# A change to a kernel

A Trainium2 kernel in raw Bass. Each change is traced through the code before it is run; then its result is given, and at the end why.

## The inputs

From the reference program:

~~~python
kernel_name = 'mk_perceiver_d2_seqx_r4_c8f04e'
~~~

The reference program's inputs, by name, type and shape:

~~~text
x: float32 [2, 256, 256]
ctx_1024: float32 [2, 4096, 256]
mask_1x1xSxS2_ik0: int32 [1, 1, 256, 4096]
L0_attn_W_DQ: float32 [256, 32]
L0_attn_b_DQ: float32 [32]
L0_attn_W_UQ: float32 [32, 1024]
L0_attn_b_UQ: float32 [1024]
L0_attn_W_DKV: float32 [256, 32]
L0_attn_b_DKV: float32 [32]
L0_attn_W_UK: float32 [32, 1024]
L0_attn_b_UK: float32 [1024]
L0_attn_W_UV: float32 [32, 1024]
L0_attn_b_UV: float32 [1024]
L0_attn_W_QR: float32 [32, 256]
L0_attn_b_QR: float32 [256]
L0_attn_W_KR: float32 [256, 32]
L0_attn_b_KR: float32 [32]
L0_attn_W_O: float32 [1024, 256]
L0_attn_b_O: float32 [256]
L0_ffn_gate_w: float32 [8, 256]
L0_ffn_we_gate: float32 [8, 256, 688]
L0_ffn_we_up: float32 [8, 256, 688]
L0_ffn_we_down: float32 [8, 688, 256]
L0_ffn_sw_gate: float32 [256, 688]
L0_ffn_sw_up: float32 [256, 688]
L0_ffn_sw_down: float32 [688, 256]
L1_xattn_w_out: float32 [256, 256]
L1_xattn_b_out: float32 [256]
L1_attn_Wq: float32 [256, 256]
L1_attn_bq: float32 [256]
L1_attn_Wk: float32 [256, 256]
L1_attn_bk: float32 [256]
L1_attn_Wv: float32 [256, 256]
L1_attn_bv: float32 [256]
L1_ffn_sim_matrix: float32 [256, 16]
L1_ffn_gates: float32 [16]
L1_ffn_q_proj: float32 [16, 256, 64]
L1_ffn_k_proj: float32 [16, 256, 64]
L1_ffn_v_proj: float32 [16, 256, 64]
L1_ffn_o_proj: float32 [16, 64, 256]
~~~

## The kernel

This version passes the check below. Parts that the changes do not touch are left out, as marked.

~~~python
from contextlib import ExitStack
import numpy as np
import concourse.bass as bass
from concourse import mybir
ALU = mybir.AluOpType
ACT = mybir.ActivationFunctionType
AX = mybir.AxisListType
F32 = mybir.dt.float32
BF16 = mybir.dt.bfloat16
I32 = mybir.dt.int32
P = 128
B, S, D = 2, 256, 256
T = B * S
TT = T // P
DC = D // P
CTX = 4096
QT = S // P
CH = 512
NCH = B * CTX // CH
SLOTS1 = 4
TURNS1 = NCH // SLOTS1
TPB = TURNS1 // B
H2, DK, DCQ, DR = 8, 128, 32, 32
UNITS2 = H2 * B
E3, F3, TOP = 8, 688, 2
FT = (F3 + P - 1) // P
FLAST = F3 - (FT - 1) * P
H4, DH4 = 16, 16
U4 = B * H4
TERMS = 6
KROWS = TERMS * DH4
KALL = KROWS + 2
GROUPS = 8
KT4 = CTX // P
RING = 4
MAXES = 2 * GROUPS
AHEAD = 4
LAG = 1
PROBS = 4
MASKED = -float((np.float32(1e20).view(np.uint32) & np.uint32(0xFFFF0000)).view(np.float32))
K_PARTS = (0, 0, 0, 1, 1, 2)
Q_PARTS = (0, 1, 2, 0, 1, 0)
NF = D // 2 + 1
E6, HD6 = 16, 64
QKV = 3 * HD6
DEEP6 = (4, 5, 6, 7, 3, 0, 1)
N_CONST = 4
N_W2 = 15
N_W5 = 9
N_W6 = 7
EPS = 1e-5
SCALE2 = float((DK + DR) ** -0.5)
SCALE4 = float(D) ** -0.5
SCALE6 = float(HD6) ** -0.5
class Arena:
    def __init__(self, tensor):
        self.t, self.at = tensor, 0
    def take(self, shape, dt=F32, parts=(0, P), at=None):
        if at is not None:
            self.at = at
        size = 2 if dt == BF16 else 4
        n = int(np.prod(shape)) * size
        n = (n + 3) // 4 * 4
        v = self.t[parts[0]:parts[1], self.at // 4:(self.at + n) // 4]
        self.at += n
        assert self.at <= self.t.shape[1] * 4, (self.at, self.t.shape)
        if dt != F32:
            v = v.bitcast(dt)
        if len(shape) == 1:
            return v
        names = "abcd"[:len(shape)]
        return v.rearrange(f"p ({' '.join(names)}) -> p {' '.join(names)}",
                           **dict(zip(names[1:], shape[1:])))
class Link:
    def __init__(self, eng, sem):
        self.eng, self.sem, self.base, self.k = eng, sem, 0, 0
    def __call__(self, ins):
        self.k += 1
        ins.then_inc(self.sem, 1)
        self.eng.wait_ge(self.sem, self.base + self.k)
    def loop(self, i, per):
        self.start, self.per = self.base + self.k, per
        self.base, self.k = self.start + i * per, 0
    def end(self, turns):
        assert self.k == self.per, (self.k, self.per)
        self.base, self.k = self.start + turns * self.per, 0
def build(nc, a, out):
    ctx = ExitStack()
    with ctx:
        def sb(name, shape, dt=F32):
            return ctx.enter_context(nc.sbuf_tensor(name, shape, dt))
        def sem(name):
            return ctx.enter_context(nc.semaphore(name))
        keys_dram = nc.dram_tensor("keys_split", (3, B * D, CTX), BF16, kind="Internal").ap()
        bank = ctx.enter_context(nc.psum_tensor("bank", [P, 8, 512], F32))
# ... lines 96 to 99 left out
        identb = sb("identb", [P, P], BF16)
# ... lines 101 to 116 left out
        red = sb("red", [P, 6, TT])
        weight = sb("weight", [P, TT, 16])
        small = sb("small", [P, 8])
        square6 = sb("square6", [P, TT + E6])
        root6 = sb("root6", [P, TT + E6])
        half = sb("half", [P, TT + E6])
        woutT = sb("woutT", [P, DC, D])
        A1 = Arena(sb("region1", [P, 16384]))
        A2 = Arena(sb("region2", [P, 12288]))
        A3 = Arena(sb("region3", [P, 16384]))
        ctx_in = [A2.take([4, D], at=0 if s == 0 else None) for s in range(SLOTS1)]
        ctxT = [A2.take([DC, CH]) for s in range(2)]
        geluT = [A2.take([2, S]) for s in range(2)]
        split = [A2.take([3, DC, CH], BF16) for s in range(2)]
        rest = [A2.take([DC, CH]) for s in range(2)]
        maskN = A3.take([QT, CTX], BF16, at=0)
        maskT = A3.take([KT4, S], BF16)
        mask_raw = A3.take([QT, CTX], I32)
        summer = sb("summer", [P, DH4 + 1])
        v2 = A1.take([TT, H2 * DK], at=0)
        oT2 = A1.take([H2, T])
        up = A1.take([2, H2 * DK])
        bv2 = A1.take([H2 * DK])
        bo2 = A1.take([D])
        wdown = A1.take([DC, 96])
        downT = A1.take([T])
        qT2 = [A1.take([T]) for s in range(2)]
        kT2 = [A1.take([T]) for s in range(2)]
        wo2 = A3.take([H2, D], at=32768)
        qrT2 = [A3.take([T]) for s in range(2)]
        p2 = [A3.take([QT, S]) for s in range(2)]
        pT2 = [A3.take([2, S]) for s in range(2)]
        sm2 = [A3.take([5, QT]) for s in range(2)]
        w3 = []
        A2.at = 0
        for s in range(2):
            w3.append((A2.take([DC, F3]), A2.take([DC, F3]), A2.take([FT, D])))
        silu = [A2.take([T]) for s in range(2)]
        hid = [A2.take([T]) for s in range(2)]
        ctx_nat = A1.take([KT4, B * D], at=0)
        qT4 = A3.take([U4, S], BF16, at=32768)
        slab = [A3.take([CTX], BF16), A3.take([CTX], BF16), A2.take([CTX], BF16, at=0), A2.take([CTX], BF16)]
        vaug = [A2.take([KT4, 32]) for s in range(2)]
        at = A2.at
        q_rows = A2.take([TT, H4, KROWS], BF16)
        q_rest = A2.take([TT, D])
        prob4 = [A2.take([4, S], at=at if s == 0 else None) for s in range(PROBS)]
# ... lines 164 to 207 left out
        ln_var, ln_rstd, xn_ready, xnT_psum, xnT_ready = (
            sem("ln_var"), sem("ln_rstd"), sem("xn_ready"), sem("xnT_psum"), sem("xnT_ready"))
        mask_ready, maskT_psum, maskT_ready = sem("mask_ready"), sem("maskT_psum"), sem("maskT_ready")
        ctx_loaded = [sem(f"ctx_loaded{s}") for s in range(SLOTS1)]
        ctxT_psum, ctxT_ready = sem("ctxT_psum"), sem("ctxT_ready")
# ... lines 213 to 216 left out
        down_psum, down_ready = sem("down_psum"), sem("down_ready")
        v2_psum, v2_ready = sem("v2_psum"), sem("v2_ready")
        proj2_psum, proj2_ready = sem("proj2_psum"), sem("proj2_ready")
        score2, nmax2, exp2, norm2 = sem("score2"), sem("nmax2"), sem("exp2"), sem("norm2")
        pT2_psum, pT2_ready = sem("pT2_psum"), sem("pT2_ready")
        o2_psum, o2_ready, y2_psum = sem("o2_psum"), sem("o2_ready"), sem("y2_psum")
        high_ready, mid_ready, low_ready = sem("high_ready"), sem("mid_ready"), sem("low_ready")
        v_blank = sem("v_blank")
        logit3_psum, slab_ones, o4_unit = sem("logit3_psum"), sem("slab_ones"), sem("o4_unit")
        in_w3 = [sem(f"in_w3_{s}") for s in range(2)]
        logit3, exp3 = sem("logit3"), sem("exp3")
        gate_psum, up_psum, silu_ready, hid_ready, hid_used = (
            sem("gate_psum"), sem("up_psum"), sem("silu_ready"), sem("hid_ready"), sem("hid_used"))
        y3_psum, y3_added = sem("y3_psum"), sem("y3_added")
        in_ctx, in_wout = sem("in_ctx"), sem("in_wout")
        q_rows_ready, qT_psum, qT_ready = sem("q_rows_ready"), sem("qT_psum"), sem("qT_ready")
        slab_loaded = [sem(f"slab_loaded{s}") for s in range(RING)]
        v_ready = sem("v_ready")
        summer_ready = sem("summer_ready")
        score4, exp4_ready = sem("score4"), sem("exp4_ready")
        max_psum, max_taken, negmax_ready, negT_psum, negT_ready = (
            sem("max_psum"), sem("max_taken"), sem("negmax_ready"), sem("negT_psum"), sem("negT_ready"))
        pv_psum, pv_copied, oT_psum, oT_used = (
            sem("pv_psum"), sem("pv_copied"), sem("oT_psum"), sem("oT_used"))
        o4_ready, o4T_psum, o4T_ready, y4_psum = (
            sem("o4_ready"), sem("o4T_psum"), sem("o4T_ready"), sem("y4_psum"))
        wout_psum, wout_ready = sem("wout_psum"), sem("wout_ready")
        in_w5, fold_psum, fold_ready = sem("in_w5"), sem("fold_psum"), sem("fold_ready")
        spec_psum, spec_ready, mag_ready, root_ready = (
            sem("spec_psum"), sem("spec_ready"), sem("mag_ready"), sem("root_ready"))
        z_ready, sum_psum, o5_ready, o5T_psum, o5T_ready, y5_psum = (
            sem("z_ready"), sem("sum_psum"), sem("o5_ready"), sem("o5T_psum"), sem("o5T_ready"), sem("y5_psum"))
        in_w6, sim_sq, logit6_psum, norm6_psum, gate_exp = (
            sem("in_w6"), sem("sim_sq"), sem("logit6_psum"), sem("norm6_psum"), sem("gate_exp"))
        pow_arg, pow_ready, exp6w_arg, exp6w = sem("pow_arg"), sem("pow_ready"), sem("exp6w_arg"), sem("exp6w")
        proj6, proj6_used, qk6_psum, qk6_ready = sem("proj6"), sem("proj6_used"), sem("qk6_psum"), sem("qk6_ready")
        qkv_ready, score6, nmax6, exp6, norm6 = (
# ... lines 254 to 259 left out
        def bf16_bank(n):
            return bank[:, n, :].bitcast(BF16)
        def cols(t, start, n=P):
            return slice(start, start + n)
        @block.sync
        def _(sp):
# ... lines 266 to 270 left out
            def load_chunk(s, c):
                sp.dma_start(ctx_in[s], chunks[bass.ds(c, 1)].rearrange("o p t d -> p (o t) d"))\
                  .then_inc(ctx_loaded[s], 16)
# ... lines 274 to 277 left out
            for c in range(DC):
                sp.dma_start(gate3[:, c, :], a["L0_ffn_gate_w"][:, c * P:(c + 1) * P].rearrange("e p -> p e"),
                             allow_slow_non_contiguous=True)\
                  .then_inc(in_gate3, 16)
            for n, name in enumerate(("DQ", "DKV", "KR")):
                sp.dma_start(bdown[32 * n:32 * n + 32, :], a["L0_attn_b_" + name].rearrange("(p o) -> p o", o=1),
                             allow_slow_non_contiguous=True)\
                  .then_inc(in_w2, 16)
                sp.dma_start(wdown[:, :, 32 * n:32 * n + 32],
                             a["L0_attn_W_" + name].rearrange("(c p) n -> p c n", p=P)).then_inc(in_w2, 16)
            sp.dma_start(bq2[:, :], a["L0_attn_b_UQ"].rearrange("(h p) -> p h", p=P), allow_slow_non_contiguous=True).then_inc(in_w2, 16)
            sp.dma_start(bk2[:, :], a["L0_attn_b_UK"].rearrange("(h p) -> p h", p=P), allow_slow_non_contiguous=True).then_inc(in_w2, 16)
            sp.dma_start(bqr2[64:96, :], a["L0_attn_b_QR"].rearrange("(h p) -> p h", p=DR), allow_slow_non_contiguous=True).then_inc(in_w2, 16)
            sp.dma_start(up[0:32, 0, :], a["L0_attn_W_UQ"]).then_inc(in_w2, 16)
            sp.dma_start(up[0:32, 1, 0:H2 * DR], a["L0_attn_W_QR"]).then_inc(in_w2, 16)
            sp.dma_start(up[32:64, 0, :], a["L0_attn_W_UK"]).then_inc(in_w2, 16)
            sp.dma_start(up[32:64, 1, :], a["L0_attn_W_UV"]).then_inc(in_w2, 16)
            sp.dma_start(bv2, a["L0_attn_b_UV"].partition_broadcast(P)).then_inc(in_w2, 16)
            sp.dma_start(bo2, a["L0_attn_b_O"].partition_broadcast(P)).then_inc(in_w2, 16)
            sp.dma_start(wout[:, :, :], a["L1_xattn_w_out"].rearrange("(c p) n -> p c n", p=P)).then_inc(in_wout, 16)
            with sp.Fori(0, TURNS1 - 1) as i:
                for s in range(SLOTS1):
                    sp.wait_ge(out1_pair, 2 * SLOTS1 * i + 2 * s + 2)
                    load_chunk(s, SLOTS1 * i + s + SLOTS1)
            sp.wait_ge(mask_ready, QT)
            sp.dma_start(wo2, a["L0_attn_W_O"].rearrange("(h p) n -> p h n", p=P)).then_inc(in_wo2, 16)
            def load_expert(s, gate, upw, down):
                g, u, d = w3[s]
                sp.dma_start(g, gate.rearrange("(c p) n -> p c n", p=P)).then_inc(in_w3[s], 16)
                sp.dma_start(u, upw.rearrange("(c p) n -> p c n", p=P)).then_inc(in_w3[s], 16)
                sp.dma_start(d[:, 0:FT - 1, :], down[0:(FT - 1) * P, :].rearrange("(c p) n -> p c n", p=P))\
                  .then_inc(in_w3[s], 16)
                sp.dma_start(d[0:FLAST, FT - 1, :], down[(FT - 1) * P:F3, :]).then_inc(in_w3[s], 16)
            def routed(e):
                return [a[n][bass.ds(e, 1)].rearrange("o a b -> (o a) b")
                        for n in ("L0_ffn_we_gate", "L0_ffn_we_up", "L0_ffn_we_down")]
            for s in range(2):
                sp.wait_ge(stored[s], 48 * NCH // 2)
            sp.wait_ge(x_added1, TURNS1 + 1)
            load_expert(0, a["L0_ffn_sw_gate"], a["L0_ffn_sw_up"], a["L0_ffn_sw_down"])
            load_expert(1, *routed(0))
            sp.wait_ge(xn_ready, 3)
            for b in range(B):
                sp.dma_start(ctx_nat[:, :, b * D:(b + 1) * D],
                             a["ctx_1024"][b].rearrange("(t p) d -> p t d", p=P)).then_inc(in_ctx, 16)
            def load_slab(s, u):
                for n, part in enumerate(K_PARTS):
                    sp.dma_start(slab[s][n * DH4:(n + 1) * DH4, :],
                                 keys_dram[part, bass.ds(u * DH4, DH4), :]).then_inc(slab_loaded[s], 16)
            for s in range(2):
                load_slab(s, s)
# ... lines 329 to 339 left out
            with sp.Fori(0, U4 // RING - 1) as i:
                for s in range(RING):
                    sp.wait_ge(score4, GROUPS * RING * i + GROUPS * (s + 1))
                    load_slab(s, RING * i + s + RING)
            sp.wait_ge(v_ready, U4)
            sp.dma_start(sim6, a["L1_ffn_sim_matrix"].rearrange("(c p) e -> p c e", p=P)).then_inc(in_gate6, 16)
            sp.dma_start(gates6, a["L1_ffn_gates"].partition_broadcast(P)).then_inc(in_gate6, 16)
            sp.wait_ge(score4, GROUPS * U4)
            sp.wait_ge(max_taken, MAXES * U4)
            for n, name in enumerate("kvq"):
                sp.dma_start(w5[:, n, :, :], a["L1_attn_W" + name].rearrange("(c p) n -> p c n", p=P)).then_inc(in_w5, 16)
                sp.dma_start(b5[:, n, :], a["L1_attn_b" + name].rearrange("(c p) -> p c", p=P), allow_slow_non_contiguous=True).then_inc(in_w5, 16)
            sp.dma_start(dft, a["c_dft"].rearrange("(c p) n -> p c n", p=P)).then_inc(in_w5, 16)
            sp.dma_start(idft, a["c_idft"][0:D, :].rearrange("(c p) n -> p c n", p=P)).then_inc(in_w5, 16)
# ... lines 354 to 365 left out
        def _(pool):
            link = Link(pool, pool_link)
            nc.gpsimd.memset(minus_half[:, :], -0.5).then_inc(setup, 1)
            nc.gpsimd.memset(half[:, :], 0.5).then_inc(setup, 1)
            nc.gpsimd.memset(ones[:, :], 1.0).then_inc(setup, 1)
            pool.wait_ge(setup, 3)
            def inverse_root(n):
                pool.wait_ge(ln_var, n + 1)
                nc.gpsimd.tensor_tensor(out=rstd[:, :], in0=var_eps[:, :], in1=minus_half[:, :], op=ALU.pow)\
                  .then_inc(ln_rstd, 1)
            def carry_wait():
                nc.gpsimd.tensor_tensor(out=small[0:1, 3:4], in0=half[0:1, 0:1], in1=half[0:1, 0:1], op=ALU.add)
            inverse_root(0)
            with pool.Fori(0, B) as b:
                with pool.Fori(0, NCH // B // 2) as j:
                    for s in range(2):
                        pool.wait_ge(low_ready, b * (NCH // B) + 2 * j + s + 1)
                        for part in range(3):
                            pool.dma_start(
                                keys_dram[part, bass.ds(b * D, D), bass.ds((2 * j + s) * CH, CH)]
                                .rearrange("(c p) f -> p c f", p=P),
                                split[s][:, part, :, :]).then_inc(stored[s], 16)
            def slab_rows_of_ones(slots):
                for s in slots:
                    nc.gpsimd.memset(slab[s][KROWS:KALL, :], 1.0).then_inc(slab_ones, 1)
                    pool.wait_ge(slab_ones, s + 1)
            inverse_root(1)
            inverse_root(2)
            pool.wait_ge(xn_ready, 3)
            slab_rows_of_ones(range(2))
            inverse_root(3)
            pool.wait_ge(v_blank, 1)
            pool.wait_ge(in_ctx, 32)
            for u in range(2):
                nc.gpsimd.tensor_copy(vaug[u][:, :, 0:DH4], ctx_nat[:, :, u * DH4:(u + 1) * DH4])\
                  .then_inc(v_ready, 1)
            pool.wait_ge(v_ready, 2)
            slab_rows_of_ones(range(2, RING))
            def next_values(s, u):
                pool.wait_ge(v_ready, u + 1)
                pool.wait_ge(pv_psum, u)
                carry_wait()
                nc.gpsimd.tensor_copy(vaug[(s + 1) % 2][:, :, 0:DH4], ctx_nat[:, :, bass.ds((u + 1) * DH4, DH4)])\
                  .then_inc(v_ready, 1)
            for s in range(1, RING):
                next_values(s, s)
            with pool.Fori(1, U4 // RING - 1) as i:
                for s in range(RING):
                    next_values(s, RING * i + s)
            for s in range(RING - 1):
                next_values(s, U4 - RING + s)
            inverse_root(4)
            pool.wait_ge(pow_arg, 1)
            nc.gpsimd.tensor_tensor(out=root6[:, TT:], in0=square6[:, TT:], in1=half[:, TT:], op=ALU.pow)\
              .then_inc(pow_ready, 1)
            inverse_root(5)
            pool.wait_ge(pow_arg, 2)
            nc.gpsimd.tensor_tensor(out=root6[:, 0:TT], in0=square6[:, 0:TT], in1=half[:, 0:TT], op=ALU.pow)\
              .then_inc(pow_ready, 1)
        @block.scalar
        def _(act):
            def norm_out(n):
                act.wait_ge(xnT_psum, n + 1)
                nc.scalar.activation(xnT[:, :, :], bank[:, 0:2, :], ACT.Copy).then_inc(xnT_ready, 1)
            norm_out(0)
            def ctxT_out(s, c):
                act.wait_ge(ctxT_psum, c + 1)
                act.wait_ge(rest_ready, c)
                nc.scalar.activation(ctxT[s % 2], bank[:, 6 * (s % 2):6 * (s % 2) + 2, :], ACT.Copy)\
                  .then_inc(ctxT_ready, 1)
            def turn1(i, more):
                for s in range(SLOTS1):
                    c = SLOTS1 * i + s
                    for p in range(2):
                        act.wait_ge(h1_ready, 2 * c + p + 1)
                        nc.scalar.activation(geluT[p].rearrange("p a b -> p (a b)"), bank[:, 2 + p, :],
                                             ACT.Gelu_apprx_tanh).then_inc(gelu_ready, 1)
                    if more or s < SLOTS1 - 1:
                        ctxT_out(s + 1, c + 1)
                    act.wait_ge(rest_ready, c + 2)
                    nc.scalar.activation(split[s % 2][:, 1, :, :], rest[s % 2], ACT.Copy).then_inc(mid_ready, 1)
# ... lines 447 to 451 left out
            for g in range(GROUPS * 2):
                act.wait_ge(maskT_psum, g + 1)
                nc.scalar.activation(maskT[:, 2 * g:2 * g + 2, :].rearrange("p a b -> p (a b)"),
                                     bf16_bank(2 + g % 2)[:, 0:512], ACT.Copy).then_inc(maskT_ready, 1)
            act.wait_ge(wout_psum, 1)
            nc.scalar.activation(woutT[:, :, :], bank[:, 4:6, 0:D], ACT.Copy).then_inc(wout_ready, 1)
# ... lines 458 to 462 left out
            def heads_out(h):
                s = h % 2
                act.wait_ge(proj2_psum, h + 1)
                nc.scalar.activation(qT2[s], bank[:, 3, :], ACT.Identity, bias=bq2[:, h:h + 1])
                nc.scalar.activation(kT2[s], bank[:, 4, :], ACT.Identity, bias=bk2[:, h:h + 1])
                nc.scalar.activation(qrT2[s][64:96, :], bank[64:96, 5, :], ACT.Identity,
                                     bias=bqr2[64:96, h:h + 1]).then_inc(proj2_ready, 1)
            def exps(n):
                s = n % 2
                act.wait_ge(nmax2, n + 1)
                for t in range(QT):
                    e = nc.scalar.activation(p2[s][:, t, :], bank[:, 6 + s, t * S:(t + 1) * S], ACT.Exp,
                                             bias=sm2[s][:, 1, t:t + 1], scale=SCALE2,
                                             accum_out=sm2[s][:, 2, t:t + 1])
                e.then_inc(exp2, 1)
            def values_out(n):
                act.wait_ge(o2_psum, n + 1)
                nc.scalar.activation(oT2[:, n // B, (n % B) * S:(n % B + 1) * S], bank[:, 2, 0:S], ACT.Copy)\
                  .then_inc(o2_ready, 1)
# ... lines 482 to 494 left out
            def silus(k0):
                for f in range(FT):
                    m = P if f < FT - 1 else FLAST
                    act.wait_ge(gate_psum, k0 + f + 1)
                    nc.scalar.activation(silu[f % 2][0:m, :], bank[0:m, f % 2, :], ACT.Silu).then_inc(silu_ready, 1)
# ... lines 500 to 510 left out
            def sums_out(u):
                act.wait_ge(pv_psum, u + 1)
                nc.scalar.activation(pv_sb, bank[:, 6, 0:S], ACT.Copy).then_inc(pv_copied, 1)
            def softmax_numerators(u, first=False):
                for g in range(GROUPS):
                    if g == LAG and not first:
                        sums_out(u - 1)
                    act.wait_ge(score4, GROUPS * u + g + 1)
                    nc.scalar.activation(prob4[g % PROBS].rearrange("p a b -> p (a b)"),
                                         bank[:, 2 * (g % 2):2 * (g % 2) + 2, :].rearrange("p a b -> p (a b)"),
                                         ACT.Exp, scale=SCALE4).then_inc(exp4_ready, 1)
            for s in range(RING):
                softmax_numerators(s, s == 0)
# ... lines 524 to 567 left out
        def _(pe):
            mm = nc.tensor.matmul
            def norm_T(n, norms=None):
                pe.wait_ge(xn_ready, norms or n + 1)
                for t in range(TT):
                    for c in range(DC):
                        last = nc.tensor.transpose(bank[:, c, t * P:(t + 1) * P], xn[:, t, c * P:(c + 1) * P], ident[:, :])
                last.then_inc(xnT_psum, 1)
                pe.wait_ge(xnT_ready, n + 1)
# ... lines 577 to 580 left out
            def ctx_T(s, c, fills):
                pe.wait_ge(ctx_loaded[s], 16 * fills)
                for t in range(4):
                    for d in range(DC):
                        last = nc.tensor.transpose(bank[:, 6 * (s % 2) + d, t * P:(t + 1) * P],
                                                   ctx_in[s][:, t, d * P:(d + 1) * P], ident[:, :])
                last.then_inc(ctxT_psum, 1)
            def turn1(b, i, more):
                for s in range(SLOTS1):
                    c = SLOTS1 * i + s
                    pe.wait_ge(ctxT_ready, c + 1)
                    for p in range(2):
                        for t in range(2):
                            f = (2 * p + t) * P
                            for d in range(DC):
                                last = mm(bank[:, 2 + p, t * S:(t + 1) * S], ctxT[s % 2][:, d, f:f + P],
                                          xnT[:, d, b * S:(b + 1) * S], start=(d == 0), stop=(d == DC - 1))
                        last.then_inc(h1_ready, 1)
                    if more or s < SLOTS1 - 1:
                        s1 = (s + 1) % SLOTS1
                        ctx_T(s1, c + 1, i + 1 if s1 else i + 2)
                    if s == 0:
                        pe.wait_ge(x_added1, i + 1)
                    for p in range(2):
                        pe.wait_ge(gelu_ready, 2 * c + p + 1)
                        for t in range(2):
                            for q in range(QT):
                                last = mm(bank[:, 4 + q, 0:D], geluT[p][:, t, q * P:(q + 1) * P],
                                          ctx_in[s][:, 2 * p + t, :], start=(s + p + t == 0),
                                          stop=(s == SLOTS1 - 1 and p + t == 2))
                        last.then_inc(out1_pair, 1)
            ctx_T(0, 0, 1)
            with pe.Fori(0, TPB) as i:
                turn1(0, i, True)
            for i in range(TPB, TURNS1):
                turn1(1, i, i < TURNS1 - 1)
            pe.wait_ge(mask_ready, QT)
            pe.wait_ge(x_added1, TURNS1 + 1)
            for g in range(GROUPS * 2):
                if g >= 2:
                    pe.wait_ge(maskT_ready, g - 1)
                for k in range(2):
                    for q in range(QT):
                        for r in range(2):
                            f = (2 * g + k) * P + 64 * (r ^ (g % 2))
                            last = nc.tensor.transpose(
                                bf16_bank(2 + g % 2)[64 * r:64 * r + 64, k * S + q * P:k * S + (q + 1) * P],
                                maskN[:, q, f:f + 64], identb[:, :])
                last.then_inc(maskT_psum, 1)
            pe.wait_ge(in_wout, 16)
            for c in range(DC):
                for o in range(DC):
                    last = nc.tensor.transpose(bank[:, 4 + c, o * P:(o + 1) * P], wout[:, o, c * P:(c + 1) * P], ident[:, :])
            last.then_inc(wout_psum, 1)
            pe.wait_ge(maskT_ready, GROUPS * 2)
            pe.wait_ge(wout_ready, 1)
            norm_T(1)
            pe.wait_ge(in_w2, 16 * N_W2)
            for c in range(DC):
                last = mm(bank[0:96, 2, :], wdown[:, c, :], xnT[:, c, :], start=(c == 0), stop=(c == DC - 1))
            last.then_inc(down_psum, 1)
            pe.wait_ge(down_ready, 1)
            def heads(h):
                if h > 0:
                    pe.wait_ge(proj2_ready, h)
                w = slice(h * DK, (h + 1) * DK)
                mm(bank[:, 3, :], up[0:32, 0, w], downT[0:32, :], start=True, stop=True)
                mm(bank[:, 4, :], up[32:64, 0, w], downT[32:64, :], start=True, stop=True)
                mm(bank[64:96, 5, :], up[0:32, 1, h * DR:(h + 1) * DR], downT[0:32, :], start=True, stop=True)\
                    .then_inc(proj2_psum, 1)
            def scores(n):
                h, b = n // B, n % B
                if b == 0:
                    pe.wait_ge(proj2_ready, h + 1)
                for q in range(QT):
                    o = bank[:, 6 + n % 2, q * S:(q + 1) * S]
                    t = b * S + q * P
                    mm(o, qT2[h % 2][:, t:t + P], kT2[h % 2][:, b * S:(b + 1) * S], start=True, stop=False)
                    last = mm(o, qrT2[h % 2][64:96, t:t + P], downT[64:96, b * S:(b + 1) * S], start=False, stop=True)
                last.then_inc(score2, 1)
            def values2(n):
                h, b = n // B, n % B
                pe.wait_ge(pT2_ready, n + 1)
                if n > 0:
                    pe.wait_ge(o2_ready, n)
                for k in range(2):
                    last = mm(bank[:, 2, 0:S], v2[:, b * QT + k, h * DK:(h + 1) * DK], pT2[n % 2][:, k, :],
                              start=(k == 0), stop=(k == 1))
                last.then_inc(o2_psum, 1)
            for n in range(TT * 2):
# ... lines 671 to 673 left out
                mm(bank[:, n % 2, :], downT[32:64, t * P:(t + 1) * P], up[32:64, 1, c * 512:(c + 1) * 512],
                   start=True, stop=True).then_inc(v2_psum, 1)
            heads(0)
            scores(0)
# ... lines 678 to 707 left out
            def down3(s, n, f, k0):
                m = P if f < FT - 1 else FLAST
                pe.wait_ge(hid_ready, k0 + f + 1)
                if f == 0:
                    pe.wait_ge(y3_added, n)
                for t in range(TT):
                    last = mm(bank[:, 4 + t, 0:D], hid[f % 2][0:m, t * P:(t + 1) * P], w3[s][2][0:m, f, :],
                              start=(f == 0), stop=(f == FT - 1))
                if f == FT - 1:
                    last.then_inc(y3_psum, 1)
# ... lines 718 to 735 left out
            for n in range(TT * 2):
# ... lines 737 to 739 left out
                for h in range(8):
                    last = nc.tensor.transpose(bf16_bank(2 + n % 2)[0:KROWS, h * P:(h + 1) * P],
                                               q_rows[:, t, hh * 8 + h, :], identb[:, :])
                last.then_inc(qT_psum, 1)
            pe.wait_ge(qT_ready, TT * 2)
            pe.wait_ge(slab_ones, 2)
            def max_piece(s, u, m):
                q, c = m % 2, m // 2
                k = u * MAXES + m
                if not isinstance(k, int) or k >= 2:
                    pe.wait_ge(max_taken, k - 1)
                mm(bank[:, 4 + q, :], qT4[0:KROWS, bass.ds(u, 1), q * P:(q + 1) * P].rearrange("p o q -> p (o q)"),
                   slab[s][0:KROWS, c * CH:(c + 1) * CH], start=True, stop=True).then_inc(max_psum, 1)
            def negmax_T(u):
                pe.wait_ge(negmax_ready, u + 1)
                for q in range(QT):
                    last = nc.tensor.transpose(bf16_bank(7)[KROWS:KALL, q * P:(q + 1) * P], negparts[:, q, 0:2],
                                               identb[:, :])
                last.then_inc(negT_psum, 1)
            def score_products(s, u, g):
                for k in range(4):
                    mm(bank[:, 2 * (g % 2) + k // 2, (k % 2) * S:(k % 2 + 1) * S],
                       slab[s][0:KALL, (4 * g + k) * P:(4 * g + k + 1) * P],
                       qT4[0:KALL, bass.ds(u, 1), :].rearrange("p o q -> p (o q)"),
                       start=(k % 2 == 0), stop=False, skip_group_check=True)
            def score_mask(g):
                for k in range(2):
                    for r in range(2):
                        i, o = slice(64 * r, 64 * r + 64), slice(64 * (r ^ k), 64 * (r ^ k) + 64)
                        last = mm(bank[o, 2 * (g % 2) + k, :], identb[i, i],
                                  maskT[i, 4 * g + 2 * k:4 * g + 2 * k + 2, :].rearrange("p a b -> p (a b)"),
                                  start=False, stop=True, skip_group_check=True)
                last.then_inc(score4, 1)
            def values_group(s, u, g):
                if g == 0:
                    pe.wait_ge(v_ready, u + 1)
                    pe.wait_ge(pv_copied, u + 1)
                pe.wait_ge(exp4_ready, GROUPS * u + g + 1)
                for k in range(4):
                    last = mm(bank[32 * k:32 * k + 32, 6, 0:S], vaug[s % 2][:, 4 * g + k, :], prob4[g % PROBS][:, k, :],
                              start=(g == 0), stop=(g == GROUPS - 1), skip_group_check=True)
                if g == GROUPS - 1:
                    last.then_inc(pv_psum, 1)
            def sum_rows(s, u):
                pe.wait_ge(pv_copied, u + 2)
                for q in range(QT):
                    o = 256 + (QT * (s % RING) + q) * (DH4 + 1)
                    last = mm(bank[:, 7, o:o + DH4 + 1], pv_sb[:, q * P:(q + 1) * P], summer[:, :], start=True, stop=True)
                if s % RING == RING - 1:
                    last.then_inc(oT_psum, 1)
            def unit(s, u, fills, first=False, left=3):
                s1, s2 = (s + 1) % RING, (s + 2) % RING
                def slab_there(r):
                    pe.wait_ge(slab_loaded[r], (fills + (1 if r < s else 0)) * 16 * TERMS)
                def piece(g, n):
                    m = AHEAD + 2 * g + n
                    if m < MAXES:
                        if left >= 1:
                            max_piece(s1, u + 1, m)
                    elif left >= 2:
                        max_piece(s2, u + 2, m - MAXES)
                for g in range(GROUPS):
                    if left >= 2 and 2 * g + AHEAD == MAXES:
                        slab_there(s2)
                    piece(g, 0)
                    if not first or g > 0:
                        pe.wait_ge(exp4_ready, GROUPS * u + g)
                    if g < GROUPS - 1:
                        score_products(s, u, g + 1)
# ... lines 809 to 835 left out
            pe.wait_ge(slab_ones, RING)
            pe.wait_ge(summer_ready, 1)
            for s in range(RING):
                unit(s, s, 1, s == 0)
# ... lines 840 to 878 left out
            for n in range(3):
                for t in range(TT):
# ... lines 881 to 884 left out
                    for c in range(DC):
                        mm(o, xnT[:, c, t * P:(t + 1) * P], fold[:, n, c, :], start=(c == 0), stop=False)
                    mm(o, ones[0:1, :], brow[0:1, n, :], start=False, stop=True).then_inc(spec_psum, 1)
            pe.wait_ge(spec_ready, 6)
            pe.wait_ge(z_ready, 1)
            for t in range(TT):
                o = bank[:, 4 + t, 0:2 * NF]
                if t % QT:
                    mm(o, ones[:, :], z5[:, t - 1, :], start=True, stop=False)
                mm(o, tri[:, :], z5[:, t, :], start=(t % QT == 0), stop=True).then_inc(sum_psum, 1)
            pe.wait_ge(o5_ready, 1)
            for t in range(TT):
# ... lines 897 to 913 left out
            for k in range(TT * E6 // 2):
                t, e = k // (E6 // 2), 2 * (k % (E6 // 2))
                if k >= len(DEEP6):
                    pe.wait_ge(proj6_used, k - len(DEEP6) + 1)
                for c in range(DC):
                    last = mm(bank[:, DEEP6[k % len(DEEP6)], 0:2 * QKV], xnT[:, c, t * P:(t + 1) * P],
# ... lines 920 to 927 left out
            for t in range(TT):
                w = S if t % QT else P
                b = t // QT
                mm(bank[:, 4 + t, 0:w], qT6[0:HD6, t * P:(t + 1) * P], kT6[0:HD6, b * S:b * S + w],
                   start=True, stop=True).then_inc(score6, 1)
            for t in range(TT):
                pe.wait_ge(norm6, t + 1)
# ... lines 935 to 942 left out
            def mix_T(t):
                pe.wait_ge(mix_ready, t + 1)
                for j in range(8):
                    last = nc.tensor.transpose(bank[:, 2 * (t % 2) + j // 4, (j % 4) * P:(j % 4 + 1) * P],
                                               mixed[t % 2][:, j * P:(j + 1) * P], ident[:, :])
                last.then_inc(mixT_psum, 1)
# ... lines 949 to 957 left out
        def _(dve):
            v = nc.vector
            link = Link(dve, dve_link)
            def layer_norm(n):
# ... lines 962 to 966 left out
                link(last)
                v.tensor_scalar(var_eps[:, :], moments[:, :, 1], EPS, None, ALU.add).then_inc(ln_var, 1)
                dve.wait_ge(ln_rstd, n + 1)
                for t in range(TT):
# ... lines 971 to 974 left out
            def wide(r, n):
                return r.unsqueeze(2).broadcast_to([P, TT, n])
            def top2(vals, n, low):
                eq, rank, first, second = (pick[:, k, :, 0:n] for k in range(4))
                order = rev[:, 0:n].unsqueeze(1).broadcast_to([P, TT, n])
                for k, hot in enumerate((first, second)):
                    src = vals if k == 0 else eq
                    link(v.tensor_reduce(red[:, 0, :], src, AX.X, ALU.max))
                    link(v.tensor_tensor(rank, src, wide(red[:, 0, :], n), ALU.is_equal))
                    link(v.tensor_tensor(rank, rank, order, ALU.mult))
                    link(v.tensor_reduce(red[:, 1, :], rank, AX.X, ALU.max))
                    link(v.tensor_tensor(hot, rank, wide(red[:, 1, :], n), ALU.is_equal))
                    if k == 0:
                        link(v.tensor_scalar(eq, hot, low, None, ALU.mult))
                        link(v.tensor_tensor(eq, eq, vals, ALU.add))
                link(v.tensor_tensor(first, first, second, ALU.add))
                return first
            dve.wait_ge(in_const, 16 * N_CONST)
            v.tensor_copy(identb[:, :], ident[:, :]).then_inc(identb_ready, 1)
            v.memset(small[0:1, 0:1], 0.0).then_inc(x_added1, 1)
            v.memset(small[0:1, 1:2], 0.0).then_inc(pv_copied, 1)
            v.memset(small[0:1, 2:3], 0.0).then_inc(rest_ready, 1)
            dve.wait_ge(in_x, 16)
            layer_norm(0)
            def mask_step(c):
                if c == 3:
                    dve.wait_ge(in_mask, 16)
                if 3 <= c < 11:
                    q, k = (c - 3) // 4, (c - 3) % 4 * 1024
                    last = v.tensor_scalar(maskN[:, q, k:k + 1024], mask_raw[:, q, k:k + 1024], 0.0, MASKED,
                                           ALU.is_equal, ALU.mult)
                    if k == 3 * 1024:
                        last.then_inc(mask_ready, 1)
            def turn1(b, i):
                for s in range(SLOTS1):
                    c, r = SLOTS1 * i + s, s % 2
                    dve.wait_ge(ctxT_ready, c + 1)
                    if c >= 2:
                        dve.wait_ge(stored[r], 48 * (SLOTS1 // 2 * i + s // 2))
                    v.tensor_copy(split[r][:, 0, :, :], ctxT[r]).then_inc(high_ready, 1)
                    dve.wait_ge(high_ready, c + 1)
                    v.tensor_tensor(rest[r], ctxT[r], split[r][:, 0, :, :], ALU.subtract).then_inc(rest_ready, 1)
                    mask_step(c)
                    dve.wait_ge(mid_ready, c + 1)
                    v.tensor_tensor(split[r][:, 2, :, :], rest[r], split[r][:, 1, :, :], ALU.subtract)\
                     .then_inc(low_ready, 1)
                dve.wait_ge(out1_pair, 2 * SLOTS1 * (i + 1))
                dve.wait_ge(x_added1, i + 1)
                xs = x[:, b * QT:(b + 1) * QT, :]
                v.tensor_tensor(xs, xs, bank[:, 4:6, 0:D], ALU.add).then_inc(x_added1, 1)
            for i in range(TURNS1):
# ... lines 1026 to 1035 left out
            def max2(n):
                s = n % 2
                dve.wait_ge(score2, n + 1)
                link(v.tensor_reduce(sm2[s][:, 0, :], bank[:, 6 + s, :].rearrange("p (q k) -> p q k", q=QT), AX.X, ALU.max))
                v.tensor_scalar(sm2[s][:, 1, :], sm2[s][:, 0, :], -SCALE2, None, ALU.mult).then_inc(nmax2, 1)
            max2(0)
            for n in range(UNITS2):
# ... lines 1043 to 1059 left out
            def hiddens(k0):
                for f in range(FT):
                    m = P if f < FT - 1 else FLAST
                    dve.wait_ge(up_psum, k0 + f + 1)
                    dve.wait_ge(silu_ready, k0 + f + 1)
                    v.tensor_tensor(hid[f % 2][0:m, :], silu[f % 2][0:m, :], bank[0:m, 2 + f % 2, :], ALU.mult)\
                     .then_inc(hid_ready, 1)
# ... lines 1067 to 1095 left out
            def term(n):
                return q_rows[:, :, :, n * DH4:(n + 1) * DH4]
# ... lines 1098 to 1108 left out
            v.tensor_reduce(summer[:, :], ident[:, :].rearrange("p (k d) -> p d k", k=4)[:, 0:DH4 + 1, :], AX.X, ALU.add)\
             .then_inc(summer_ready, 1)
            dve.wait_ge(qT_ready, TT * 2)
            def take_max(s, u, m):
                k = u * MAXES + m
                q, c = m % 2, m // 2
                dve.wait_ge(max_psum, k + 1)
                v.memset(small[0:1, 4 + q:5 + q], 0.0)
                v.tensor_tensor_reduce(out=junk[q], in0=bank[:, 4 + q, :], in1=maskN[:, q, c * CH:(c + 1) * CH], scale=1.0,
                                       scalar=-3.0e38, op0=ALU.add, op1=ALU.max, accum_out=cmax[s][:, q, c:c + 1])\
                 .then_inc(max_taken, 1)
            def negmax_parts(s, u):
                dve.wait_ge(max_taken, u * MAXES + MAXES)
                link(v.tensor_reduce(negmax[:, 0, :], cmax[s], AX.X, ALU.max, negate=True))
                link(v.tensor_copy(negparts[:, :, 0], negmax[:, 0, :]))
                v.tensor_tensor(negparts[:, :, 1], negmax[:, 0, :], negparts[:, :, 0], ALU.subtract)\
                 .then_inc(negmax_ready, 1)
            def negmax_row(u):
                dve.wait_ge(negT_psum, u + 1)
                v.tensor_copy(qT4[KROWS:KALL, bass.ds(u, 1), :].rearrange("p o q -> p (o q)"),
                              bf16_bank(7)[KROWS:KALL, 0:S]).then_inc(negT_ready, 1)
            def rows_out(i):
                dve.wait_ge(oT_psum, i + 1)
                sums = bank[:, 7, 256:256 + RING * QT * (DH4 + 1)].rearrange("p (u q d) -> p u q d", u=RING, q=QT)
                link(v.reciprocal(orec, sums[:, :, :, DH4]))
                v.tensor_tensor(o4[:, :, bass.ds(i * RING * DH4, RING * DH4)].rearrange("p q (u d) -> p q u d", u=RING),
                                sums[:, :, :, 0:DH4].rearrange("p u q d -> p q u d"),
                                orec.rearrange("p u q -> p q u").unsqueeze(3).broadcast_to([P, QT, RING, DH4]),
                                ALU.mult).then_inc(o4_unit, 1)
            def unit(s, u, before=None, left=2):
                if left >= 1:
                    for m in range(AHEAD, MAXES):
# ... lines 1141 to 1167 left out
            rows_out(U4 // RING - 1)
            dve.wait_ge(o4_unit, U4 // RING)
            dve.wait_ge(in_wout, 32)
            v.tensor_tensor(x[:, :, :], x[:, :, :], bo4.unsqueeze(1).broadcast_to([P, TT, D]), ALU.add)\
# ... lines 1172 to 1192 left out
            def product(o, l, r, tmp, sign):
                add, sub = (ALU.add, ALU.subtract) if sign > 0 else (ALU.subtract, ALU.add)
                v.tensor_tensor(o[:, :, re], l[:, :, re], r[:, :, re], ALU.mult)
                link(v.tensor_tensor(tmp[:, :, re], l[:, :, im], r[:, :, im], ALU.mult))
                link(v.tensor_tensor(o[:, :, re], o[:, :, re], tmp[:, :, re], sub))
                v.tensor_tensor(o[:, :, im], l[:, :, im], r[:, :, re], ALU.mult)
                link(v.tensor_tensor(tmp[:, :, im], l[:, :, re], r[:, :, im], ALU.mult))
                return v.tensor_tensor(o[:, :, im], o[:, :, im], tmp[:, :, im], add)
            dve.wait_ge(mag_ready, 3)
            link(product(z5, spec[:, 0, :, :], spec[:, 1, :, :], mag, 1))
            def scale_by_inverse(o, m):
                link(v.reciprocal(m, m))
                for c in (re, im):
                    last = v.tensor_tensor(o[:, :, c], o[:, :, c], m, ALU.mult)
                return last
# ... lines 1208 to 1220 left out
            link(v.tensor_tensor(sq6, xn[:, :, :], xn[:, :, :], ALU.mult))
            v.tensor_reduce(square6[:, 0:TT], sq6, AX.X, ALU.add).then_inc(pow_arg, 1)
            dve.wait_ge(pow_ready, 2)
            link(v.tensor_scalar(root6[:, 0:TT], root6[:, 0:TT], 1e-12, None, ALU.max))
# ... lines 1225 to 1227 left out
            def row(r):
                return r.unsqueeze(1).broadcast_to([P, TT, E6])
# ... lines 1230 to 1247 left out
            for k in range(TT * E6 // 2):
                t, e = k // (E6 // 2), 2 * (k % (E6 // 2))
                dve.wait_ge(proj6, k + 1)
                for j in range(2):
# ... lines 1252 to 1257 left out
                    else:
                        v.scalar_tensor_tensor(qkv[:, t, :], src, wt, qkv[:, t, :], ALU.mult, ALU.add)\
                         .then_inc(proj6_used, 1)
                        dve.wait_ge(proj6_used, k + 1)
            v.tensor_copy(small[:, 0:1], red[:, 0, 0:1]).then_inc(qkv_ready, 1)
            for t in range(TT):
                dve.wait_ge(score6, t + 1)
# ... lines 1265 to 1267 left out
                link(v.scalar_tensor_tensor(p6[:, t, lo:lo + P], bank[:, 4 + t, lo:lo + P], SCALE6, causal[:, :],
                                            ALU.mult, ALU.add))
                v.tensor_reduce(row6[:, 2, t:t + 1], p6[:, t, 0:lo + P], AX.X, ALU.max, negate=True).then_inc(nmax6, 1)
            for t in range(TT):
                w = S if t % QT else P
                dve.wait_ge(exp6, t + 1)
                link(v.reciprocal(row6[:, 0, t:t + 1], row6[:, 3, t:t + 1]))
                v.tensor_scalar(p6[:, t, 0:w], p6[:, t, 0:w], row6[:, 0, t:t + 1], None, ALU.mult).then_inc(norm6, 1)
                dve.wait_ge(pT6_psum, t + 1)
                v.tensor_copy(pT6[:, t, :, :].rearrange("p a b -> p (a b)")[:, 0:w], bank[:, t % 2, 0:w])\
# ... lines 1278 to 1305 left out
def kernel(**inputs):
# ... lines 1307 to 1310 left out
    for name, value in list(inputs.items()) + list(constants().items()):
        array = np.ascontiguousarray(value)
        arrays[f"in_{name}"] = array
        views[name] = nc.dram_tensor(f"in_{name}", array.shape, mybir.dt.from_np(array.dtype),
                                     kind="ExternalInput").ap()
    out = nc.dram_tensor("out", (B, S, D), F32, kind="ExternalOutput").ap()
# ... lines 1317 to 1320 left out
~~~

## The check

Each version is built for the chip and then run in the instruction-level simulator with its race detector on. The run must end, and the outputs must be finite and agree with the reference within bounds. A version can fail by a data race, a semaphore race, a deadlock, NaN or inf, wrong values, a read of memory that it has not written, or a refusal by the build. The simulator fills memory that was never written with NaN and refuses most reads of bytes that still belong to an earlier tile.

## Change 1, to the kernel above

~~~diff
--- before.py
+++ after.py
@@ -36,7 +36,9 @@
 MAXES = 2 * GROUPS
 AHEAD = 4
 LAG = 1
+CAPPED = (0, 2, 4)
 PROBS = 4
+CEILING = 2.0 ** 100
 MASKED = -float((np.float32(1e20).view(np.uint32) & np.uint32(0xFFFF0000)).view(np.float32))
 K_PARTS = (0, 0, 0, 1, 1, 2)
 Q_PARTS = (0, 1, 2, 0, 1, 0)
@@ -132,6 +134,9 @@
         maskN = A3.take([QT, CTX], BF16, at=0)
         maskT = A3.take([KT4, S], BF16)
         mask_raw = A3.take([QT, CTX], I32)
+        capN = A3.take([QT, CTX], BF16, at=32768)
+        unmasked = sb("unmasked", [P, QT, 2])
+        cap_low = sb("cap_low", [P, QT])
         summer = sb("summer", [P, DH4 + 1])
         v2 = A1.take([TT, H2 * DK], at=0)
         oT2 = A1.take([H2, T])
@@ -232,7 +237,7 @@
         q_rows_ready, qT_psum, qT_ready = sem("q_rows_ready"), sem("qT_psum"), sem("qT_ready")
         slab_loaded = [sem(f"slab_loaded{s}") for s in range(RING)]
         v_ready = sem("v_ready")
-        summer_ready = sem("summer_ready")
+        summer_ready, capped, ceiled = sem("summer_ready"), sem("capped"), sem("ceiled")
         score4, exp4_ready = sem("score4"), sem("exp4_ready")
         max_psum, max_taken, negmax_ready, negT_psum, negT_ready = (
             sem("max_psum"), sem("max_taken"), sem("negmax_ready"), sem("negT_psum"), sem("negT_ready"))
@@ -299,7 +304,7 @@
                 for s in range(SLOTS1):
                     sp.wait_ge(out1_pair, 2 * SLOTS1 * i + 2 * s + 2)
                     load_chunk(s, SLOTS1 * i + s + SLOTS1)
-            sp.wait_ge(mask_ready, QT)
+            sp.wait_ge(maskT_ready, 2 * GROUPS)
             sp.dma_start(wo2, a["L0_attn_W_O"].rearrange("(h p) n -> p h n", p=P)).then_inc(in_wo2, 16)
             def load_expert(s, gate, upw, down):
                 g, u, d = w3[s]
@@ -407,13 +412,24 @@
                 carry_wait()
                 nc.gpsimd.tensor_copy(vaug[(s + 1) % 2][:, :, 0:DH4], ctx_nat[:, :, bass.ds((u + 1) * DH4, DH4)])\
                   .then_inc(v_ready, 1)
-            for s in range(1, RING):
-                next_values(s, s)
+            def cap_unit(s, u, more):
+                for j, g in enumerate(CAPPED):
+                    pool.wait_ge(exp4_ready, GROUPS * u + g + 1)
+                    nc.gpsimd.tensor_tensor(out=small[0:1, 6:7], in0=half[0:1, 0:1], in1=half[0:1, 0:1], op=ALU.add)
+                    pr = prob4[g % PROBS].rearrange("p a b -> p (a b)")
+                    nc.gpsimd.tensor_scalar(pr, pr, CEILING, None, ALU.min).then_inc(ceiled, 1)
+                    pool.wait_ge(ceiled, len(CAPPED) * u + j + 1)
+                    nc.gpsimd.tensor_tensor(out=pr, in0=pr, in1=maskT[:, 4 * g:4 * g + 4, :].rearrange("p a b -> p (a b)"),
+                                            op=ALU.mult).then_inc(capped, 1)
+                    if more and j == len(CAPPED) // 2:
+                        next_values(s, u)
+            for s in range(RING):
+                cap_unit(s, s, s > 0)
             with pool.Fori(1, U4 // RING - 1) as i:
                 for s in range(RING):
-                    next_values(s, RING * i + s)
-            for s in range(RING - 1):
-                next_values(s, U4 - RING + s)
+                    cap_unit(s, RING * i + s, True)
+            for s in range(RING):
+                cap_unit(s, U4 - RING + s, s < RING - 1)
             inverse_root(4)
             pool.wait_ge(pow_arg, 1)
             nc.gpsimd.tensor_tensor(out=root6[:, TT:], in0=square6[:, TT:], in1=half[:, TT:], op=ALU.pow)\
@@ -621,11 +637,9 @@
                     pe.wait_ge(maskT_ready, g - 1)
                 for k in range(2):
                     for q in range(QT):
-                        for r in range(2):
-                            f = (2 * g + k) * P + 64 * (r ^ (g % 2))
-                            last = nc.tensor.transpose(
-                                bf16_bank(2 + g % 2)[64 * r:64 * r + 64, k * S + q * P:k * S + (q + 1) * P],
-                                maskN[:, q, f:f + 64], identb[:, :])
+                        f = (2 * g + k) * P
+                        last = nc.tensor.transpose(bf16_bank(2 + g % 2)[:, k * S + q * P:k * S + (q + 1) * P],
+                                                   (capN if g // 2 in CAPPED else maskN)[:, q, f:f + P], identb[:, :])
                 last.then_inc(maskT_psum, 1)
             pe.wait_ge(in_wout, 16)
             for c in range(DC):
@@ -758,23 +772,28 @@
                 last.then_inc(negT_psum, 1)
             def score_products(s, u, g):
                 for k in range(4):
-                    mm(bank[:, 2 * (g % 2) + k // 2, (k % 2) * S:(k % 2 + 1) * S],
-                       slab[s][0:KALL, (4 * g + k) * P:(4 * g + k + 1) * P],
-                       qT4[0:KALL, bass.ds(u, 1), :].rearrange("p o q -> p (o q)"),
-                       start=(k % 2 == 0), stop=False, skip_group_check=True)
+                    last = mm(bank[:, 2 * (g % 2) + k // 2, (k % 2) * S:(k % 2 + 1) * S],
+                              slab[s][0:KALL, (4 * g + k) * P:(4 * g + k + 1) * P],
+                              qT4[0:KALL, bass.ds(u, 1), :].rearrange("p o q -> p (o q)"),
+                              start=(k % 2 == 0), stop=(g in CAPPED and k % 2 == 1), skip_group_check=True)
+                if g in CAPPED:
+                    last.then_inc(score4, 1)
             def score_mask(g):
+                if g in CAPPED:
+                    return
                 for k in range(2):
-                    for r in range(2):
-                        i, o = slice(64 * r, 64 * r + 64), slice(64 * (r ^ k), 64 * (r ^ k) + 64)
-                        last = mm(bank[o, 2 * (g % 2) + k, :], identb[i, i],
-                                  maskT[i, 4 * g + 2 * k:4 * g + 2 * k + 2, :].rearrange("p a b -> p (a b)"),
-                                  start=False, stop=True, skip_group_check=True)
+                    last = mm(bank[:, 2 * (g % 2) + k, :], identb[:, :],
+                              maskT[:, 4 * g + 2 * k:4 * g + 2 * k + 2, :].rearrange("p a b -> p (a b)"),
+                              start=False, stop=True, skip_group_check=True)
                 last.then_inc(score4, 1)
             def values_group(s, u, g):
                 if g == 0:
                     pe.wait_ge(v_ready, u + 1)
                     pe.wait_ge(pv_copied, u + 1)
-                pe.wait_ge(exp4_ready, GROUPS * u + g + 1)
+                if g in CAPPED:
+                    pe.wait_ge(capped, len(CAPPED) * u + CAPPED.index(g) + 1)
+                else:
+                    pe.wait_ge(exp4_ready, GROUPS * u + g + 1)
                 for k in range(4):
                     last = mm(bank[32 * k:32 * k + 32, 6, 0:S], vaug[s % 2][:, 4 * g + k, :], prob4[g % PROBS][:, k, :],
                               start=(g == 0), stop=(g == GROUPS - 1), skip_group_check=True)
@@ -1003,8 +1022,19 @@
                     q, k = (c - 3) // 4, (c - 3) % 4 * 1024
                     last = v.tensor_scalar(maskN[:, q, k:k + 1024], mask_raw[:, q, k:k + 1024], 0.0, MASKED,
                                            ALU.is_equal, ALU.mult)
-                    if k == 3 * 1024:
-                        last.then_inc(mask_ready, 1)
+                    if c == 10:
+                        link(last)
+                elif 11 <= c < 15:
+                    q, k = (c - 11) // 2, (c - 11) % 2
+                    last = v.tensor_reduce(unmasked[:, q, k:k + 1], maskN[:, q, k * 2048:(k + 1) * 2048], AX.X, ALU.max)
+                    if c == 14:
+                        link(last)
+                        link(v.tensor_reduce(cap_low[:, :], unmasked[:, :, :], AX.X, ALU.max))
+                        link(v.tensor_scalar(cap_low[:, :], cap_low[:, :], 1.0 / MASKED, 1.0 / CEILING, ALU.mult, ALU.mult))
+                elif c == 15:
+                    for q in range(QT):
+                        v.tensor_scalar(capN[:, q, :], maskN[:, q, :], 0.0, cap_low[:, q:q + 1], ALU.is_equal, ALU.max)\
+                         .then_inc(mask_ready, 1)
             def turn1(b, i):
                 for s in range(SLOTS1):
                     c, r = SLOTS1 * i + s, s % 2
~~~

### Trace

1. Hunks, in order.
- Constants: `CAPPED = (0, 2, 4)`, `CEILING = 2**100`.
- Buffers: `capN` in A3 at byte 32768; `unmasked` [P,2,2] and `cap_low` [P,2], fp32.
- Semaphores `capped`, `ceiled`.
- SP: the `wo2` load now waits `maskT_ready >= 16` instead of `mask_ready >= 2`.
- Pool: `cap_unit` clamps `prob4[g % 4]`, multiplies it by `maskT`, and calls `next_values` inside.
- PE mask transposes: full 128x128 blocks, source `capN` or `maskN`.
- PE scores: capped groups increment `score4` from `score_products`; `score_mask` skips them and is otherwise one full matmul per bank.
- `values_group`: capped groups wait on `capped`.
- DVE `mask_step`: link at c=10, reduces at c=11..14, `capN` at c=15, `mask_ready` moved there.

2. Does `capN` fit, and what does it overlay? `maskN` takes 2*4096*2 = 16384 bytes, `maskT` 32*256*2 = 16384, so `mask_raw` starts at 32768 and ends at 65536, the size of A3. `capN` is 32768..49152, over the q=0 half of `mask_raw`. Those bytes are read at c=3..6 by DVE and overwritten at c=15 by DVE, whose queue is FIFO, with a `link(last)` completion wait at c=10 between. Later takes restart with `at=32768`, so no offset shifts. The standalone growth is 24 bytes per partition.

3. Who next writes 32768..49152? `wo2` covers 32768..40960, `qrT2` reaches 45056, `p2` reaches 49152. The `wo2` DMA waits for all 16 `maskT_ready`; each follows a `maskT_psum` from the PE transposes, so every PE read of `capN` is finished. `qrT2` and `p2` are written by ScalarE after its own wait on `maskT_psum` 16. With the old wait, `wo2` could have overwritten `capN`; the changed line closes this. Can SP now block anyone? `wout` and the chunks are issued before this wait, and the mask transposes wait only on `mask_ready`, `x_added1` and, from group 2 on, ScalarE's `maskT_ready`, so no cycle forms through it.

4. DVE counts. `NCH` = 2*4096/512 = 16, so c runs 0..15 over four static turns and c=15 is reached. `mask_ready` gets one increment for each q, total 2, matching PE's `mask_ready, QT`. At c=11..14 (q,k) is (0,0),(0,1),(1,0),(1,1), each over 2048 columns. The link at c=14 waits the last reduce, and the earlier three precede it in the FIFO. Both `cap_low` operations are linked, so the pointer scalar at c=15 is not stale. The `link` calls sit in an unrolled loop, so `Link.loop` counting is not upset in the printed part.

5. Values of `capN`. A row with any unmasked key has maximum 0, so `cap_low` is 0 up to sign and `capN` is 1 or 0. A wholly masked row has maximum MASKED, giving about 2^-100, a normal bf16 exponent. For that row `negmax` is about 1e20 and a capped score gives exp = inf; `min` makes it 2^100, times 2^-100 is 1, and uncapped groups give exp(0) = 1. The uniform row is kept. Ordinary masked keys give a clamped finite value times 0, with no inf*0. An intermediate inf would arise only in a wholly masked row; the mask's contents are not printed, so a small risk stays.

6. Transposes. Old code swapped 64-row halves for odd transpose groups, and the old `score_mask` swapped back. Both sides are replaced together: f = (2g+k)*128 lands in `maskT` chunk 2g+k, all 128 partitions. Transpose group g belongs to score group g//2, whose chunks are 4(g//2)..+3, so `g // 2 in CAPPED` picks the right source. Input, identity and PSUM view are all bf16, runs even and aligned. The new `score_mask` adds `identb` times 512 columns into one bank at full height, which is legal.

7. `score4` counts: one increment per group, from products for 0, 2, 4 and from the mask for 1, 3, 5, 6, 7; eight per unit still. The printed waits use eight per unit. Is the capped result complete in PSUM? k=0 has `first_mm` and clears the bank's bits, k=1 writes disjoint columns with clear bits and overwrites; the increment is on k=3, and matmuls complete in program order. The k=0 half never sees a stop flag, but the PSUM page says `last_mm` has no observable effect, and the check is skipped. SP's slab reload waits the group 7 increment, an uncapped group whose mask matmul follows all its products.

8. Pool data order, unit 0 group 0: waits `exp4_ready >= 1`, does the small dummy add, clamps in place, increments `ceiled`, waits `ceiled >= 1`, multiplies by `maskT[:, 0:4, :]` (1024 columns against 4*256) and increments `capped`. Middle, u=10, g=2: exp4 83, ceiled 32, capped 32; `CAPPED.index(2)` = 1 gives 3*10+1+1 = 32. Last, u=31, g=4: exp4 253, capped 96. SBUF operands only, so GpSimd can access them. `maskT` was written by ScalarE before its exps, hence ordered through `exp4_ready`. The new dummy writes column 6 of `small`; printed users take 0..5.

9. Can ScalarE overwrite `prob4[g % 4]` with group g+4 while Pool still works on g? ScalarE waits only for `score4` of g+4. PE issues that score at iteration g+3. The lines placing `values_group` (809 to 835) are left out; LAG = 1 and `sums_out` at g == LAG point to values(g) at iteration g+1. values(g) waits `capped`, so Pool's write, the PE read and the later score form a chain. The same holds across units: slot 0 from group 4 is reused by group 0 of u+1, scored at iteration 7, after values(4) at iteration 5.

10. Deadlock through `next_values`? It runs after CAPPED[1] = 2, waiting `v_ready >= u+1` and `pv_psum >= u`. The latter comes from values(7) of unit u-1, which needs no capping and is issued around iteration 0 of unit u. The group 4 cap follows it and depends on nothing circular. Unit u+1 needs `v_ready` u+2, supplied in unit u. Trip totals: u=1..3, then 4..27, then 28..30, thirty copies plus two = 32 = U4, as SP's `v_ready, U4` wait expects. The `vaug` slot being rewritten was last read by unit u-1, which the `pv_psum` wait covers. `slab_ones` reaches RING before the first cap, so PE can start.

11. Reuse after the heads: the `w5` load waits all 256 `score4`. Pool's last `prob4` and `maskT` reads, at group 4, precede values(4) and so the score of group 7, under the placement of step 9. `inverse_root(4)` follows the last cap.

12. Weighing: no fault is certain. The riskiest new access is Pool's in-place update of `prob4`, closed on the read side by `pe.wait_ge(capped, len(CAPPED) * u + CAPPED.index(g) + 1)` and on reuse by the later `score4`. The remaining risks are the hidden unit body and the intermediate inf of a wholly masked row. The forecast is that it passes.

Verdict before the run: it passes the check (chance of passing: 84 in 100).

### Result

The version passed the check. It also gave the right result on a Trainium2 chip.

## Why change 1 passed

A near version produced NaN or inf:

~~~text
NonfiniteError: bank has 29 nan elements, 0.04425048828125%
~~~

From that version to this one:

~~~diff
--- before.py
+++ after.py
@@ -305,5 +305,5 @@
                     sp.wait_ge(out1_pair, 2 * SLOTS1 * i + 2 * s + 2)
                     load_chunk(s, SLOTS1 * i + s + SLOTS1)
-            sp.wait_ge(mask_ready, QT)
+            sp.wait_ge(maskT_ready, 2 * GROUPS)
             sp.dma_start(wo2, a["L0_attn_W_O"].rearrange("(h p) n -> p h n", p=P)).then_inc(in_wo2, 16)
             def load_expert(s, gate, upw, down):
@@ -416,5 +416,5 @@
                 for j, g in enumerate(CAPPED):
                     pool.wait_ge(exp4_ready, GROUPS * u + g + 1)
-                    carry_wait()
+                    nc.gpsimd.tensor_tensor(out=small[0:1, 6:7], in0=half[0:1, 0:1], in1=half[0:1, 0:1], op=ALU.add)
                     pr = prob4[g % PROBS].rearrange("p a b -> p (a b)")
                     nc.gpsimd.tensor_scalar(pr, pr, CEILING, None, ALU.min).then_inc(ceiled, 1)
~~~

The weakest place is the region of A3 from byte 32768. `capN = A3.take([QT, CTX], BF16, at=32768)` fills 32768..49152, and `wo2` fills 32768..40960, which is exactly the q=0 half of `capN`. PE reads `capN` in the mask transposes. DVE raises `mask_ready` when `capN` has been written, so `mask_ready` says nothing about PE's reads. `sp.wait_ge(maskT_ready, 2 * GROUPS)` is reached only after ScalarE has copied all 16 transposed groups, and each copy waits for its `maskT_psum`, so every read of `capN` is over before the DMA starts.

The near version kept `sp.wait_ge(mask_ready, QT)`. That wait opens the `wo2` load before PE starts transposing, since PE also waits for the last `x_added1`, which DVE raises after `mask_ready`. Float32 weights then land under bf16 reads, and a low half-word can be a NaN pattern. The message fits: if 29 elements are 0.04425048828125%, the whole is 65536 elements, the 128 x 512 of `bf16_bank(2 + g % 2)[:, 0:512]`. The message names only `bank`, so the exact reader is likely this one. The other differing line moves a dummy write from column 3 to column 6 of `small`, and nothing links it to a NaN in `bank`.

The deciding rule comes from the code: a reused region is free after its last reader, not after its writer.

The trace in hindsight. The forecast was right. Step 3 decided it: it found the `wo2` overlay and the changed wait, which is the near version's fault. Step 5 is false in "An intermediate inf would arise only in a wholly masked row". In the capped groups no mask is added before `ACT.Exp`, so an ordinary masked key whose scaled score exceeds the unmasked maximum by more than about 88.7 also overflows float32; the clamp makes it finite before the multiply. The pass settles that doubt for these inputs only. The offsets, 32 copies, `capped` 96 and `exp4_ready` 253 recount correctly. Steps 9 and 11 rest on the left-out unit body for where `values_group` stands; step 12 ranked the `prob4` access above the `wo2` overlay.

To carry over. When a change lays a new buffer over bytes that a later DMA fills, list the new buffer's last reader and check that the DMA waits on a semaphore raised after that read, not on the one that marks the buffer written.
